# A change to a kernel

A Trainium2 kernel in raw Bass. Each change is traced through the code before it is run; then its result is given, and at the end why.

## The inputs

From the reference program:

~~~python
kernel_name = 'mk_decoder_preln_d4_seqx_r8_e74a7a'
~~~

The reference program's inputs, by name, type and shape:

~~~text
x: float32 [4, 512, 128]
ctx_1024: float32 [4, 32, 128]
mask_BxSxS2_bk0: bool [4, 512, 32]
mask_SxS2_ik1: int32 [512, 32]
L0_attn_ln1_g: float32 [128]
L0_attn_ln1_b: float32 [128]
L0_attn_wq: float32 [128, 128]
L0_attn_wk: float32 [128, 128]
L0_attn_wv: float32 [128, 128]
L0_attn_wo: float32 [128, 128]
L0_attn_ln2_g: float32 [128]
L0_attn_ln2_b: float32 [128]
L0_attn_w1: float32 [128, 512]
L0_attn_w2: float32 [512, 128]
L0_xattn_Wq: float32 [128, 128]
L0_xattn_Wkv: float32 [128, 256]
L0_xattn_Wproj: float32 [128, 128]
L0_xattn_bproj: float32 [128]
L0_ffn_gate_w: float32 [128, 8]
L0_ffn_gate_b: float32 [8]
L0_ffn_w1: float32 [8, 128, 1024]
L0_ffn_b1: float32 [8, 1024]
L0_ffn_w2: float32 [8, 512, 128]
L0_ffn_b2: float32 [8, 128]
L1_attn_rms_weight: float32 [128]
L1_attn_w_A: float32 [128, 128]
L1_attn_b_A: float32 [128]
L1_attn_w_x: float32 [128, 128]
L1_attn_w_sidegate: float32 [128, 128]
L1_attn_w_output: float32 [128, 128]
L1_attn_w_o: float32 [128, 128]
L1_xattn_Wq: float32 [128, 128]
L1_xattn_Wk: float32 [128, 128]
L1_xattn_Wv: float32 [128, 128]
L1_ffn_norm1_w: float32 [128]
L1_ffn_w1: float32 [512, 128]
L1_ffn_act_scale: float32 [1]
L1_ffn_act_bias: float32 [1]
L1_ffn_norm2_w: float32 [512]
L1_ffn_w2: float32 [128, 512]
L2_attn_qkv_w: float32 [3072, 128]
L2_attn_z_w: float32 [1024, 128]
L2_attn_b_w: float32 [8, 128]
L2_attn_a_w: float32 [8, 128]
L2_attn_conv_w: float32 [3072, 1, 4]
L2_attn_dt_bias: float32 [8]
L2_attn_A_log: float32 [8]
L2_attn_norm_w: float32 [128]
L2_attn_out_w: float32 [128, 1024]
L2_xattn_Wq: float32 [128, 128]
L2_xattn_bq: float32 [128]
L2_xattn_Wk: float32 [128, 128]
L2_xattn_bk: float32 [128]
L2_xattn_Wv: float32 [128, 128]
L2_xattn_bv: float32 [128]
L2_xattn_Wo: float32 [128, 128]
L2_xattn_bo: float32 [128]
L2_ffn_gate_w: float32 [64, 128]
L2_ffn_w_gate: float32 [64, 96, 128]
L2_ffn_w_up: float32 [64, 96, 128]
L2_ffn_w_down: float32 [64, 128, 96]
L3_attn_Wq: float32 [128, 128]
L3_attn_bq: float32 [128]
L3_attn_Wk: float32 [128, 128]
L3_attn_bk: float32 [128]
L3_attn_Wv: float32 [128, 128]
L3_attn_bv: float32 [128]
L3_attn_Wo: float32 [128, 128]
L3_attn_bo: float32 [128]
L3_attn_gamma: float32 [128]
L3_attn_beta: float32 [128]
L3_xattn_Wq: float32 [128, 128]
L3_xattn_bq: float32 [128]
L3_xattn_Wk: float32 [128, 128]
L3_xattn_bk: float32 [128]
L3_xattn_Wv: float32 [128, 128]
L3_xattn_bv: float32 [128]
L3_xattn_Wo: float32 [128, 128]
L3_xattn_bo: float32 [128]
L3_ffn_Wm: float32 [1536, 128]
L3_ffn_Wp: float32 [128, 1536]
L3_ffn_Wc1: float32 [32, 128]
L3_ffn_Wc2: float32 [1536, 32]
~~~

## The kernel

This version passes the check below. Parts that the changes do not touch are left out, as marked.

~~~python
import itertools
from contextlib import ExitStack, contextmanager
import numpy as np
import concourse.bass as bass
from concourse import mybir
ALU = mybir.AluOpType
ACT = mybir.ActivationFunctionType
AX = mybir.AxisListType
F32 = mybir.dt.float32
F32R = mybir.dt.float32r
BF16 = mybir.dt.bfloat16
I32 = mybir.dt.int32
B, S, D, M = 4, 512, 128, 32
T = B * S
P = 128
NT, TB = T // P, S // P
# ... lines 17 to 23 stand in the diff
def zero(nc):
    nc.clear_and_free_semaphores(counted)
    nc.all_engine_barrier()
    counted.clear()
@contextmanager
def stage(nc, names):
    sems = {n: nc.alloc_semaphore(f"{n}_{nc.next_id()}") for n in names.split()}
    with nc.Block() as block:
        yield block, sems
    counted.extend(sems.values())
    if len(counted) > 80:
# ... lines 35 to 47 left out
def norm(nc, k, src, dst, eps, inner=None, scaled=None, onto=None):
    with ExitStack() as mem, stage(nc, "centred squared var ln inv used ratio ln2 inv2 chain") as (block, s):
        sb = lambda n, w: mem.enter_context(nc.sbuf_tensor(f"{n}_{nc.next_id()}", [P, w], F32))
# ... lines 51 to 111 left out
def l0_attention(nc, k, x, y, a, res):
    names = ("centred squared var ln inv gained y_ready a_ready k_tok v_tok q_feat kv den proj k_min k_exp k_phi v_copy q_min q_exp q_phi "
             "kv_mask log rec_ready o_ready done zeroed")
    with ExitStack() as mem, stage(nc, names) as (block, s):
        sb = lambda n, w: mem.enter_context(nc.sbuf_tensor(f"{n}_{nc.next_id()}", [P, w], F32))
# ... lines 117 to 121 left out
        def _(pool):
            zeros = k.big[:, 0:SORTED * D]
            nc.gpsimd.memset(zeros, 0.0).then_inc(s["zeroed"], 1)
            pool.wait_ge(s["zeroed"], 1)
            for rows in k.sorted_rows:
                pool.dma_start(rows.rearrange("(n p) d -> p n d", p=P), zeros.rearrange("p (n d) -> p n d", d=D)).then_inc(k.cleared, 16)
# ... lines 128 to 261 left out
def l0_lookup_mlp(nc, k, res, y, x):
    C = 4
    N = B * C
    names = "centred squared var ln inv h_ready added up rounded limited grid act down done chain"
    with ExitStack() as mem, stage(nc, names) as (block, s):
        sb = lambda n, w: mem.enter_context(nc.sbuf_tensor(f"{n}_{nc.next_id()}", [P, w], F32))
# ... lines 268 to 388 left out
def cross_attention(nc, k, x, y, q, pre, names, biased, mask=None, terms=(), spare=False):
    G, scale = 4, HD ** -0.5
# ... lines 391 to 394 left out
    with ExitStack() as mem, stage(nc, sems) as (block, s):
        sb = lambda n, w, dt=F32: mem.enter_context(nc.sbuf_tensor(f"{n}_{nc.next_id()}", [P, w], dt))
# ... lines 397 to 416 left out
        def _(pe):
# ... lines 418 to 477 left out
            def add_up(b):
# ... lines 479 to 489 left out
                mm.then_inc(s["values"], 1)
# ... lines 491 to 517 left out
        def _(act):
# ... lines 519 to 545 left out
            for j in range(B + 1):
                if j < B:
                    act.wait_ge(s["scored"], j + 1)
                    after(act, s["values"], j - 1)
# ... lines 550 to 560 left out
        def _(dve):
            own = k.w["own_head"].unsqueeze(1).unsqueeze(3).broadcast_to([P, B, G, M])
# ... lines 563 to 566 left out
            def maximum(b):
# ... lines 568 to 571 left out
                for half in range(2):
                    src = k.all_ps[:, (4 + 2 * half) * S:(6 + 2 * half) * S].rearrange("p (c t h m) -> p c t h m", c=2, t=TB, m=M)
                    dst = most[b % 2][:, :].rearrange("p (t c r) -> p c t r", t=TB, c=G)[:, 2 * half:2 * half + 2, :, 0:G]
                    ins = nc.vector.tensor_reduce(dst, src, AX.X, ALU.max)
# ... lines 576 to 581 left out
            def normalise(b):
                dve.wait_ge(s["rec"], b + 1)
                dve.wait_ge(s["values"], b + 1)
# ... lines 585 to 589 left out
            nc.vector.tensor_copy(crep[:, :].rearrange("p (b r m) -> p b r m", b=B, r=G),
                                  k.ctx.rearrange("p (b m) -> p b m", b=B).unsqueeze(2).broadcast_to([P, B, G, M])).then_inc(s["repeated"], 1)
# ... lines 592 to 597 left out
            nc.vector.tensor_tensor(kbig[:, :].rearrange("p (b h m) -> p b h m", b=B, h=G),
                                    keys.rearrange("p (b m) -> p b m", b=B).unsqueeze(2).broadcast_to([P, B, G, M]), own, ALU.mult).then_inc(s["k_spread"], 1)
            for e, term in zip(put, terms):
                nc.vector.tensor_scalar(e[:, :].rearrange("p (h m) -> p h m", h=G), ident.unsqueeze(1).broadcast_to([P, G, M]),
# ... lines 602 to 604 left out
            else:
                nc.vector.tensor_copy(own4[:, :].rearrange("p (h d) -> p h d", h=G), ident[:, 0:G].unsqueeze(2).broadcast_to([P, G, HD])).then_inc(s["consts"], 1)
            scaled(0)
            nc.vector.tensor_scalar(minus[:, :].rearrange("p (h m) -> p h m", h=G), ident[:, 0:G].unsqueeze(2).broadcast_to([P, G, M]),
# ... lines 609 to 611 left out
            if biased:
                vals = p[1][:, 0:S]
                nc.vector.tensor_tensor(vals.rearrange("p (b e) -> p b e", b=B), seen[1].rearrange("p (b e) -> p b e", b=B),
                                        k.w[pre + "bv"].unsqueeze(1).broadcast_to([P, B, P]), ALU.add).then_inc(s["v_added"], 1)
                dve.wait_ge(s["v_added"], 1)
            nc.vector.tensor_tensor(vbig[:, :].rearrange("p (n e) -> p n e", e=M), vals.rearrange("p (n e) -> p n e", e=M),
                                    pick.unsqueeze(1).broadcast_to([P, B * G, M]), ALU.mult).then_inc(s["v_spread"], 1)
# ... lines 619 to 650 left out
def three(nc, out, w_, data, cur, start, stop):
    (dh, dl), (ph, pl) = data, w_
    nc.tensor.matmul(out, pl, dh[:, cur], start=start, stop=False)
    nc.tensor.matmul(out, ph, dl[:, cur], start=False, stop=False)
# ... lines 655 to 681 stand in the diff
        ring = lambda n: k.big[:, N * P + n % SLOTS * W_COLS:][:, 0:W_COLS]
        found = lambda t, i: k.big[:, N * P + SLOTS * W_COLS + (t * 2 + i) * P:][:, 0:P]
        sg, h = (lambda n, c: a[:, n % 2 * S + c * P:][:, 0:P]), (lambda n, c: a[:, 2 * S + n % 2 * S + c * P:][:, 0:P])
        xc, small, spots = k.ps[0:B], (k.ps[4], k.ps[7]), k.ps[5:7]
        gate_bank, up_bank, down_bank = (lambda n: k.ps[2 * (n % 2)]), (lambda n: k.ps[2 * (n % 2) + 1]), (lambda n: k.ps[5 + n % 2][:, 0:P])
        by8 = lambda m: m.rearrange("p (t e) -> p t e", e=G)
        mine = lambda m, g, w_=G: m[:, blocks[g][0] * w_:(blocks[g][-1] + 1) * w_]
        @block.sync
        def _(sp):
            def fetch(n):
                g = group_of(n)
# ... lines 693 to 695 left out
                sp.dma_start(ring(n), k.ap["experts"][bass.ds(row, P), :]).then_inc(s[f"w_{n % SLOTS}"], 16)
            def bring(g):
                sp.wait_ge(s[f"scattered_{g}"], 16 * 2 * len(blocks[g]))
                for lo, hi, loaded in ((0, FOUR, "x_first"), (FOUR, limits[0], "x_in_0")) if g == 0 else ((0, limits[g], f"x_in_{g}"),):
# ... lines 700 to 712 stand in the diff
                g = group_of(n)
                sp.wait_ge(s["evicted"], n + 1)
# ... lines 715 to 727 stand in the diff
                    pool.wait_ge(s["normed"], t // TB + 1)
                    for i in range(2):
                        nc.gpsimd.indirect_dma_start(out=rows_in[g], out_offset=bass.IndirectOffsetOnAxis(where[:, i * NT + t:][:, 0:1], 0), in_=y[:, sl(t, P)], in_offset=None).then_inc(s[f"scattered_{g}"], 16)
            for g, bs in enumerate(blocks):
                for slot in range(4):
                    pool.wait_ge(s[f"stored_{slot}"], 16 * len(range(slot, firsts[g + 1], 4)))
                for t in bs:
                    for i in range(2):
                        nc.gpsimd.indirect_dma_start(out=found(t, i), out_offset=None, in_=rows_out[g], in_offset=bass.IndirectOffsetOnAxis(where[:, i * NT + t:][:, 0:1], 0)).then_inc(s[f"got_{t // TB}"], 16)
        @block.tensor
        def _(pe):
# ... lines 739 to 742 left out
            def score(g):
                pe.wait_ge(s["cg_ready"], 1)
                for t in blocks[g]:
                    mm = nc.tensor.matmul(small[g][:, sl(t, G)], x[:, sl(t, P)], cg[:, :], start=True, stop=True)
                mm.then_inc(s["logits"], 1)
            def place(g):
                n = len(blocks[g])
# ... lines 750 to 752 left out
                for i in range(n):
                    later = oh[g][:, sl(i, G)].unsqueeze(1).broadcast_to([P, n - i, G])
                    mm = nc.tensor.matmul(by8(spots[g][:, (i + 1) * G:(n + 1) * G]), k.ones, later, start=False, stop=i == n - 1)
                mm.then_inc(s["positions"], 1)
            def turn(q):
                after(pe, s["laid"], q)
                for n in range(FOUR * q, min(FOUR * q + FOUR, N)):
                    pe.wait_ge(s["x_first" if n < FOUR else f"x_in_{group_of(n)}"], 16)
# ... lines 761 to 775 left out
            def down(n):
                pe.wait_ge(s["hidden"], C * (n + 1))
                after(pe, s["evicted"], n - 1)
                for c in range(C):
                    mm = nc.tensor.matmul(down_bank(n), h(n, c), ring(n)[:, sl(2 * C + c, P)], start=c == 0, stop=c == C - 1)
                mm.then_inc(s["down"], 1)
            def flip(b):
                pe.wait_ge(s["weighed"], b // 2 + 1)
                after(pe, s["flat"], b)
                for i in range(TB):
                    mm = nc.tensor.transpose(k.ps[7][0:G, sl(i, P)], w8[:, sl(TB * b + i, G)], k.ident)
                mm.then_inc(s["flipped"], 1)
            def join(b):
                pe.wait_ge(s["mixed"], b + 1)
                pe.wait_ge(s["flat"], B)
                pe.wait_ge(s["bias_in"], 16)
                after(pe, s["done"], b)
                nc.tensor.matmul(k.ps[7], b2[0:G, :], w8t[0:G, sl(b)], start=True, stop=False)
                for i in range(TB):
# ... lines 795 to 807 stand in the diff
                if n % FOUR == 1 and n // FOUR + 1 < turns:
                    turn(n // FOUR + 1)
                if n < N:
                    inner(n)
                if n:
                    down(n - 1)
                if n in (2, 4, 6, 8):
# ... lines 815 to 821 stand in the diff
            def square(b):
                act.wait_ge(s["centred"], b + 1)
                after(act, s["summed"], b - 1)
# ... lines 825 to 831 stand in the diff
            def exponents(g):
                act.wait_ge(s["shifted"], g + 1)
                nc.scalar.activation(mine(d, g, G), mine(d, g, G), ACT.Exp).then_inc(s["exps"], 1)
            def lay(q):
                act.wait_ge(s["turned"], q + 1)
                n = min(FOUR, N - FOUR * q) * P
                nc.scalar.activation(xt[:, q % 2 * S:][:, 0:n], k.ps[4][:, 0:n], ACT.Copy).then_inc(s["laid"], 1)
            def flat(b):
                act.wait_ge(s["flipped"], b + 1)
                nc.scalar.activation(w8t[0:G, sl(b)], k.ps[7][0:G, :], ACT.Copy).then_inc(s["flat"], 1)
# ... lines 842 to 852 stand in the diff
                if n % FOUR == 1 and n // FOUR + 1 < turns:
                    lay(n // FOUR + 1)
                if n in (3, 5, 7, 9):
# ... lines 856 to 862 left out
        def _(dve):
            link = Chain(dve, s["chain"])
            def sum_squares(b):
                dve.wait_ge(s["squared"], b + 1)
                nc.vector.tensor_reduce(var[:, sl(b, TB)], sq[:, sl(b % 2)].rearrange("p (t d) -> p t d", d=D), AX.X, ALU.add).then_inc(s["summed"], 1)
            def choose(g):
                n = len(blocks[g])
# ... lines 870 to 873 left out
                link(nc.vector.tensor_tensor(logit, by8(mine(small[g], g)), r.unsqueeze(2).broadcast_to([P, n, G]), ALU.mult))
                link(nc.vector.tensor_tensor(logit, logit, k.w["L0_ffn_gate_b"].unsqueeze(1).broadcast_to([P, n, G]), ALU.add))
                this, other = logit.unsqueeze(3).broadcast_to(wide), logit.unsqueeze(2).broadcast_to(wide)
                before = k.w["before8"].rearrange("p (i j) -> p i j", j=G).unsqueeze(1).broadcast_to(wide)
                pair4 = lambda m: m[:, 0:n * G * G].rearrange("p (t i j) -> p t i j", i=G, j=G)
                nc.vector.tensor_tensor(pair4(gt), other, this, ALU.is_gt)
# ... lines 880 to 882 left out
                link(nc.vector.tensor_reduce(mine(rank, g), gt[:, 0:n * G * G].rearrange("p (a j) -> p a j", j=G), AX.X, ALU.add))
                nc.vector.tensor_scalar(oh[g][:, 0:n * G], mine(rank, g), 2.0, None, ALU.is_lt).then_inc(s["chosen"], 1)
            def normed(b):
                rs = var[:, sl(b, TB)].unsqueeze(2).broadcast_to([P, TB, D])
                tokens = lambda m: m.rearrange("p (t d) -> p t d", d=D)
                nc.vector.tensor_tensor(tokens(y[:, sl(b)]), tokens(xc[b]), rs, ALU.mult).then_inc(s["normed"], 1)
            def pick(dst, g, values):
                n = len(blocks[g])
                half = lambda i: sel[:, i * n * G:(i + 1) * n * G]
                for i in range(2):
                    ins = nc.vector.scalar_tensor_tensor(out=half(i), in0=mine(rank, g), scalar=float(i), in1=values, op0=ALU.is_equal, op1=ALU.mult)
                    if i:
                        link(ins)
                lo = blocks[g][0]
                return nc.vector.tensor_reduce(dst[:, :].rearrange("p (i t) -> p i t", i=2)[:, :, lo:lo + n], sel[:, 0:2 * n * G].rearrange("p (i t e) -> p i t e", i=2, e=G), AX.X, ALU.add)
            def locate(g):
                n, lim = len(blocks[g]), limits[g]
                counts = spots[g][:, n * G:(n + 1) * G]
                square8 = lambda m: m[:, :].rearrange("p (i j) -> p i j", j=G)
# ... lines 902 to 909 stand in the diff
                link(nc.vector.scalar_tensor_tensor(out=by8(at[:, 0:n * G]), in0=tiled, scalar=float(P), in1=by8(spots[g][:, 0:n * G]), op0=ALU.mult, op1=ALU.add))
                link(pick(spot, g, at[:, 0:n * G]))
                lo = blocks[g][0]
# ... lines 913 to 919 stand in the diff
                n = len(blocks[g])
                link(nc.vector.tensor_reduce(mine(mx, g, 1), by8(mine(lg, g)), AX.X, ALU.max))
                nc.vector.tensor_tensor(by8(mine(d, g)), by8(mine(lg, g)), mine(mx, g, 1).unsqueeze(2).broadcast_to([P, n, G]), ALU.subtract).then_inc(s["shifted"], 1)
            def weigh(g):
                n = len(blocks[g])
                dve.wait_ge(s["exps"], g + 1)
                link(nc.vector.scalar_tensor_tensor(out=mine(d, g), in0=mine(rank, g), scalar=2.0, in1=mine(d, g), op0=ALU.is_lt, op1=ALU.mult))
                link(nc.vector.tensor_reduce(mine(tot, g, 1), by8(mine(d, g)), AX.X, ALU.add))
                link(nc.vector.reciprocal(mine(tot, g, 1), mine(tot, g, 1)))
                nc.vector.tensor_tensor(by8(mine(w8, g)), by8(mine(d, g)), mine(tot, g, 1).unsqueeze(2).broadcast_to([P, n, G]), ALU.mult).then_inc(s["weighed"], 1)
                dve.wait_ge(s["weighed"], g + 1)
# ... lines 931 to 948 left out
                    link(nc.vector.tensor_scalar(cur, found(t, 0), share[:, t:t + 1], None, ALU.mult))
                    mixed = nc.vector.scalar_tensor_tensor(out=cur, in0=found(t, 1), scalar=share[:, NT + t:][:, 0:1], in1=cur, op0=ALU.mult, op1=ALU.add)
                mixed.then_inc(s["mixed"], 1)
# ... lines 952 to 967 stand in the diff
                    hidden(n)
                if n:
                    evict(n - 1)
                if n in MIX_AT:
# ... lines 972 to 980 stand in the diff
    sems = ("centred squared var ln inv y_ready a_ready mixed keys values kcopied vcopied gates value sig driven gated proj summed "
            "q_ps q scores shifted exps weights turned copied out done chain")
    with ExitStack() as mem, stage(nc, sems) as (block, s):
        sb = lambda n, w_, p=P: mem.enter_context(nc.sbuf_tensor(f"{n}_{nc.next_id()}", [p, w_], F32))
        sq, rs, ts, fg, sd, gt, h = ([sb(n, S) for _ in range(2)] for n in ("sq", "rs", "ts", "fg", "sd", "gt", "h"))
        kt, v, p, mx = sb("kt", B * M), sb("v", B * D, M), [sb("p", 2 * TB * M) for _ in range(2)], sb("mx", 8 * TB)
# ... lines 987 to 997 left out
        def _(pe):
# ... lines 999 to 1016 left out
            def project_out(b):
# ... lines 1018 to 1020 left out
                after(pe, s["summed"], b)
                nc.tensor.matmul(out_bank, k.w["L1_attn_w_o"], h[b % 2][:, :], start=True, stop=True).then_inc(s["proj"], 1)
            def centre_again(b):
                pe.wait_ge(s["summed"], b + 1)
# ... lines 1025 to 1034 left out
            def queries(b):
                pe.wait_ge(s["y_ready"], B + b + 1)
                pe.wait_ge(s["summed"], B)
# ... lines 1038 to 1052 left out
            def outputs(b):
# ... lines 1054 to 1056 left out
                nc.tensor.matmul(sum_bank[b % 2], v[:, sl(b, D)], pt[b % 2][:, :], start=True, stop=True).then_inc(s["out"], 1)
# ... lines 1058 to 1060 left out
            for b in range(B):
                mm = nc.tensor.matmul(out_bank[0:M, sl(b, D)], k.ctx[:, sl(b, M)], k.w["L1_xattn_Wv"], start=True, stop=True)
            mm.then_inc(s["values"], 1)
# ... lines 1064 to 1100 left out
        def _(act):
# ... lines 1102 to 1114 left out
            def sigmoids(b):
                after(act, s["gated"], b - 1)
                for j, (dst, bias) in enumerate(((sd, 0.0), (fg, k.w["L1_attn_b_A"]), (gt, 0.0))):
# ... lines 1118 to 1131 left out
            def queries(b):
                act.wait_ge(s["q_ps"], b + 1)
                nc.scalar.activation(a[:, sl(b)], q_bank[b % 2], ACT.Copy, scale=D ** -0.5).then_inc(s["q"], 1)
# ... lines 1135 to 1145 left out
            act.wait_ge(s["values"], 1)
# ... lines 1147 to 1177 left out
        def _(dve):
# ... lines 1179 to 1198 left out
            def add(b):
                dve.wait_ge(s["proj"], b + 1)
                dve.wait_ge(s["mixed"], b + 1)
                nc.vector.tensor_tensor(x[:, sl(b)], x[:, sl(b)], out_bank, ALU.add).then_inc(s["summed"], 1)
# ... lines 1203 to 1205 left out
            def shift(pair):
# ... lines 1207 to 1244 left out
def layer5(nc, k, x, y, a):
    F, C, U, TU = 512, 4, NT // 2, 2
# ... lines 1247 to 1250 left out
    with ExitStack() as mem, stage(nc, names) as (block, s):
        sb = lambda n, w_, dt=F32: mem.enter_context(nc.sbuf_tensor(f"{n}_{nc.next_id()}", [P, w_], dt))
# ... lines 1253 to 1333 left out
        def _(act):
# ... lines 1335 to 1339 left out
            def invert(g):
                act.wait_ge(s["summed"], 2 * (g + 1))
# ... lines 1342 to 1399 left out
        def _(dve):
            link = Chain(dve, s["chain"])
            def weighted(b):
# ... lines 1403 to 1408 left out
                nc.vector.tensor_reduce(ss1[:, sl(b, TB)], tiles(sq[b % 2][:, :]), AX.X, ALU.add).then_inc(s["summed"], 1)
# ... lines 1410 to 1487 left out
def layer8(nc, k, x, y, a):
    G, F, PAIRS, R, LAG = 64, 96, B // 2, 3, 3
# ... lines 1490 to 1493 left out
    N = len(units)
    names = ("centred squared var ln inv y_ready y_high y_low w_high w_low gate up silu even odd h high low down done logits shifted exps turned stored chain rep_0 rep_1 rep_2")
    table = nc.dram_tensor(f"routing_{nc.next_id()}", (G, T), F32).ap()
    with ExitStack() as mem, stage(nc, names) as (block, s):
        sb = lambda n, w_, dt=F32: mem.enter_context(nc.sbuf_tensor(f"{n}_{nc.next_id()}", [P, w_], dt))
# ... lines 1499 to 1513 left out
        loads, last = [0] * R, []
# ... lines 1515 to 1518 left out
        def _(sp):
# ... lines 1520 to 1526 left out
            for q in range(N // 2):
# ... lines 1528 to 1534 left out
                for e, lo, hi in rows_of(j):
                    sp.dma_start(dst[lo:hi, :], table[e:e + 1, tokens].broadcast_to([hi - lo, 2 * S])).then_inc(s[f"rep_{q % R}"], 16)
        @block.gpsimd
        def _(pool):
# ... lines 1539 to 1549 left out
            for m in range(N // 2):
                n = 2 * m + 1
                pool.wait_ge(s["silu"], n + 1)
                pool.wait_ge(s[f"rep_{m % R}"], last[m])
# ... lines 1554 to 1646 left out
        def _(dve):
# ... lines 1648 to 1656 left out
            def shift(pair):
# ... lines 1658 to 1661 left out
                nc.vector.tensor_tensor(tile(sc[:, sl(pair)]), logits, most.unsqueeze(2).broadcast_to([P, HALF, G]), ALU.subtract).then_inc(s["shifted"], 1)
# ... lines 1663 to 1715 left out
            for m in range(N // 2):
                dve.wait_ge(s["silu"], 2 * m + 1)
                dve.wait_ge(s[f"rep_{m % R}"], last[m])
# ... lines 1719 to 1738 left out
        sb = lambda n, w_, dt=F32: mem.enter_context(nc.sbuf_tensor(f"{n}_{nc.next_id()}", [P, w_], dt))
# ... lines 1740 to 1758 left out
def delta_rule(nc, k, x, y, bufs, g, beta, nbeta, gam, ngam, rest, tot, HH):
# ... lines 1760 to 1776 left out
    with stage(nc, names) as (block, s):
# ... lines 1778 to 1831 left out
        def _(pool):
            def whole(i):
# ... lines 1834 to 1837 left out
                nc.gpsimd.tensor_tensor(d, d, tap_of(i)[:, :, c:], ALU.add).then_inc(s["whole"], 1)
# ... lines 1839 to 1862 left out
            for slot, u, phase, n in steps():
# ... lines 1864 to 1868 left out
                elif phase == KEEP:
                    pool.wait_ge(s["ed"], nth(u, n))
                    pairs4 = heads4(ex[:, sl(n)])
                    nc.gpsimd.affine_select(out=pairs4, in_=pairs4, pattern=[[0, GH], [1, P]], compare_op=ALU.is_ge, fill=0.0,
                                            base=0, channel_multiplier=-1).then_inc(s["kept"], 1)
# ... lines 1874 to 1878 left out
                elif phase == MASK:
                    pool.wait_ge(s["ea"], nth(u, 1))
                    after(pool, s["y"], rise(u - 1, 3))
                    for j in range(4):
                        rows = sl(j, C32)
                        after(pool, s["masked"], 4 * u + j)
                        nc.gpsimd.affine_select(out=heads8(nt)[rows], in_=heads8(ea[u])[rows, :, rows], pattern=[[0, HH], [1, C32]],
                                                compare_op=ALU.is_gt, fill=0.0, base=0, channel_multiplier=-1).then_inc(s["masked"], 1)
# ... lines 1887 to 1908 left out
        def _(pe):
# ... lines 1910 to 1955 left out
            for slot, u, phase, n in steps():
# ... lines 1957 to 1970 left out
                elif phase == KK:
                    pe.wait_ge(s["whole"], CHANS * (u // 2 + 1))
# ... lines 1973 to 2206 left out
        def _(dve):
# ... lines 2208 to 2238 left out
                    link(nc.vector.tensor_copy(after_r, k.w["after"]))
# ... lines 2240 to 2254 left out
            for slot, u, phase, n in steps():
# ... lines 2256 to 2317 left out
                elif phase == SCALE_O:
                    dve.wait_ge(s["inv"], nth(u, n))
                    o = heads4(at[u][:, sl(n)])
                    nc.vector.tensor_tensor(o, o, rstd_[:, sl(n, GH)].unsqueeze(2).broadcast_to([P, GH, P]), ALU.mult).then_inc(s["normed"], 1)
# ... lines 2322 to 2328 left out
def causal_attention(nc, k, x, y, a):
    GROUPS, UNITS, KEEP, LAG = 4, 16, 4, 3
# ... lines 2331 to 2337 left out
    with ExitStack() as mem, stage(nc, names) as (block, s):
        sb = lambda n, w, dt=F32: mem.enter_context(nc.sbuf_tensor(f"{n}_{nc.next_id()}", [P, w], dt))
# ... lines 2340 to 2354 left out
        def _(pool):
# ... lines 2356 to 2373 left out
            for u in range(B * UNITS):
                for p in range(2):
                    pool.wait_ge(s["weights"], 2 * u + p + 1)
                    diagonal = pt[u % KEEP][:, sl(p, 2 * S)].rearrange("p (g q) -> p g q", g=2)[:, :, 0:P]
                    nc.gpsimd.affine_select(out=diagonal, in_=diagonal, pattern=[[0, 2], [1, P]], compare_op=ALU.is_ge, fill=0.0,
                                            base=0, channel_multiplier=-1).then_inc(s["kept"], 1)
# ... lines 2380 to 2382 left out
        def _(pe):
# ... lines 2384 to 2402 left out
            def project_v(b):
                pe.wait_ge(s["q_out"], GROUPS * (b + 1))
# ... lines 2405 to 2441 left out
            def values(u):
                b, m = divmod(u, UNITS)
                j, c = divmod(m, TB)
                w = (TB - c) * P
                pe.wait_ge(s["kept"], 2 * (u + 1))
                if m % 8 == 0:
                    after(pe, s["copied"], u // 8)
                if m == 0:
                    pe.wait_ge(s["v_spread"], b + 1)
                for g in range(GROUPS):
                    mm = nc.tensor.matmul(k.ps[6][sl(g, 32), c * P:], vj[b % 2][:, c * S + (4 * g + j) * 32:][:, 0:32], pt[u % KEEP][:, g * S:][:, 0:w],
                                          start=m % 8 == 0, stop=m % 8 == 7, tile_position=(0, 32 * g))
                mm.then_inc(s["summed"], 1)
            def shift_sums(half):
                pe.wait_ge(s["copied"], half + 1)
                pe.wait_ge(s["q_shifted"], GROUPS * min((half + 1) // 2 + 1, B))
# ... lines 2458 to 2485 left out
            for u in range(B * UNITS + LAG):
                b, m = divmod(u, UNITS)
                if u < B * UNITS:
                    if m % TB == 0:
                        pe.wait_ge(s["q_shifted"], u // TB + 1)
                    if m == 0:
                        pe.wait_ge(s["k_own"] if b < 2 else s["k_own_late"], GROUPS * (b % 2 + 1))
# ... lines 2493 to 2585 left out
        def _(dve):
            def add_rows(b):
                dve.wait_ge(s["v_ps"], b + 1)
                nc.vector.tensor_tensor(a[:, sl(b)].rearrange("p (t e) -> p t e", t=TB), k.ps[6].rearrange("p (t e) -> p t e", t=TB),
                                        k.w["L3_attn_bv"].unsqueeze(1).broadcast_to([P, TB, P]), ALU.add).then_inc(s["v_out"], 1)
            def most(b, n):
# ... lines 2592 to 2598 left out
                nc.vector.tensor_reduce(dst, src, AX.X, ALU.max).then_inc(s["most"], 1)
                if n == LOOKS - 1 or looks[n + 1][0] != i:
                    dve.wait_ge(s["most"], at + 1)
                    nc.vector.tensor_reduce(mx[b][:, sl(i, P)].rearrange("p (h e) -> p h e", e=8)[:, :, 0],
                                            part[:, i * 3 * H:(i * 3 + kind + 1) * H].rearrange("p (k h) -> p h k", h=H), AX.X, ALU.max).then_inc(s["m_ready"], 1)
            def shift(b):
# ... lines 2605 to 2608 left out
            def own_keys(b):
                dve.wait_ge(s["summed"], UNITS * (b - 1))
# ... lines 2611 to 2625 left out
            def copy_sums(half):
                dve.wait_ge(s["summed"], 8 * (half + 1))
# ... lines 2628 to 2674 left out
def layer11(nc, k, x, y, a):
    F, R, K, CAND, ROUNDS = 1536, 32, 512, 32, 6
    C, FEW = F // P, K // P
    wm, wp = k.big[:, 0:F], k.big[:, F:2 * F]
    per_step = "up act down out pooled r_ps r scores shifted exps counts reached turned count total decided".split()
    with ExitStack() as mem:
        sb = lambda n, w_, dt=F32, p=P: mem.enter_context(nc.sbuf_tensor(f"{n}_{nc.next_id()}", [p, w_], dt))
# ... lines 2682 to 2688 left out
        base, trial, digit = sb("base", 1, I32), sb("trial", 1, I32), sb("digit", 1, I32)
        total = sb("total", T)
        kth = base[:, :].bitcast(F32)
        sems = ("centred squared var ln inv y_ready up act pooled_ps pooled r_ps r scores negated exps counts reached down copied added stored "
                "placed same total decided chain")
        with stage(nc, sems) as (block, s):
# ... lines 2695 to 2707 left out
            def _(pool):
                nc.gpsimd.tensor_copy(same[:, :], k.w["same_batch"]).then_inc(s["same"], 1)
                for b in range(B):
                    pool.wait_ge(s["copied"], b + 1)
                    pool.wait_ge(s["placed"], b + 1)
                    nc.gpsimd.tensor_tensor(total[:, sl(b)], x[:, sl(b)], a[:, sl(b)], ALU.add).then_inc(s["added"], 1)
            @block.tensor
            def _(pe):
# ... lines 2716 to 2761 left out
                for n in range(ROUNDS):
                    pe.wait_ge(s["counts"], n + 1)
# ... lines 2764 to 2766 left out
                pe.wait_ge(s["counts"], ROUNDS + 1)
# ... lines 2768 to 2803 left out
            def _(dve):
# ... lines 2805 to 2820 left out
                for n in range(ROUNDS):
                    at = k.candidate[:, 0:1] if n == 0 else trial[:, :]
                    link(nc.vector.tensor_scalar(m[:, :], p[:, :], at.bitcast(F32), None, ALU.is_ge, ALU.add, accum_out=c1[:, :]))
                    nc.vector.tensor_scalar(hit_bf[:, :], c1[:, :], float(K), None, ALU.is_ge).then_inc(s["counts"], 1)
# ... lines 2825 to 2831 left out
                    nc.vector.tensor_tensor(base[:, :], base[:, :], digit[:, :], ALU.bitwise_or).then_inc(s["placed"], 1)
                dve.wait_ge(s["placed"], ROUNDS)
# ... lines 2834 to 2837 left out
                nc.vector.tensor_scalar(seen[:, 0:1], c1[:, :], 1.0 / (CAND * B * K), None, ALU.mult).then_inc(s["counts"], 1)
                dve.wait_ge(s["total"], 1)
                nc.vector.tensor_scalar(going[:, :], tiny[0][:, 0:1], 0.7, None, ALU.is_ge).then_inc(s["decided"], 1)
                dve.wait_ge(s["decided"], 1)
        def map_pe(pe, s, blocks):
            N = B * blocks
            def down(n):
# ... lines 2845 to 2848 left out
                nc.tensor.matmul(k.ps[4 + b % 2][:, :], wp[:, sl(c, P)], h[:, sl(n % 2)], start=c == 0, stop=c == blocks - 1).then_inc(s["down"], 1)
            for n in range(N):
                after(pe, s["act"], n - 3)
                nc.tensor.matmul(k.ps[n % 4][:, :], wm[:, sl(n % blocks, P)], y[:, sl(n // blocks)], start=True, stop=True).then_inc(s["up"], 1)
# ... lines 2853 to 2855 left out
        def map_act(act, s, blocks):
            for n in range(B * blocks):
                b, c = divmod(n, blocks)
# ... lines 2859 to 2861 left out
        def map_dve(dve, s, link, blocks):
            for b in range(B):
                dve.wait_ge(s["down"], blocks * (b + 1))
# ... lines 2865 to 2871 left out
        def mark(dve, link, sem):
            link(nc.vector.tensor_scalar(m[:, :], p[:, :], kth, None, ALU.is_gt, ALU.add, accum_out=c1[:, :]))
            link(nc.vector.tensor_scalar(c2[:, :], c1[:, :], -1.0, float(K), ALU.mult, ALU.add))
            link(nc.vector.tensor_scalar(eq[:, :], p[:, :], kth, None, ALU.is_equal))
            link(nc.vector.tensor_tensor_scan(cum[:, :], k.ones[:, 0:1].broadcast_to([P, F]), eq[:, :], 0.0, ALU.mult, ALU.add))
# ... lines 2877 to 2883 left out
        def choose_pe(pe, s):
# ... lines 2885 to 2890 left out
            for n in range(ROUNDS):
                pe.wait_ge(s["counts"], n + 1)
                nc.tensor.matmul(k.ps[7][:, 0:1], k.w["same_batch"], hit[:, :], start=True, stop=True).then_inc(s["reached"], 1)
            pe.wait_ge(s["counts"], ROUNDS + 1)
# ... lines 2895 to 2900 left out
        def choose_dve(dve, s, link):
            dve.wait_ge(s["r_ps"], 1)
            nc.vector.tensor_scalar(r1[:, :].rearrange("r (b c) -> r b c", b=B), k.ps[6][0:3 * R, 0:B].unsqueeze(2).broadcast_to([3 * R, B, CAND]),
# ... lines 2904 to 2907 left out
            link(nc.vector.tensor_reduce(c1[:, :], p[:, :], AX.X, ALU.max))
            nc.vector.tensor_scalar(p[:, :], p[:, :], c1[:, :], None, ALU.subtract).then_inc(s["shifted"], 1)
            dve.wait_ge(s["exps"], 1)
            link(nc.vector.tensor_reduce(c1[:, :], p[:, :], AX.X, ALU.add))
            link(nc.vector.reciprocal(c1[:, :], c1[:, :]))
            link(nc.vector.tensor_scalar(p[:, :], p[:, :], c1[:, :], None, ALU.mult))
            link(nc.vector.memset(base[:, :], 0))
            for n in range(ROUNDS):
                link(nc.vector.tensor_tensor(trial[:, :], base[:, :], k.candidate[:, n:n + 1], ALU.bitwise_or))
                link(nc.vector.tensor_scalar(m[:, :], p[:, :], trial[:, :].bitcast(F32), None, ALU.is_ge, ALU.add, accum_out=c1[:, :]))
                nc.vector.tensor_scalar(hit[:, :], c1[:, :], float(K), None, ALU.is_ge).then_inc(s["counts"], 1)
# ... lines 2919 to 2921 left out
                link(nc.vector.tensor_tensor(base[:, :], base[:, :], digit[:, :], ALU.bitwise_or))
            mark(dve, link, s["counts"])
# ... lines 2924 to 2926 left out
            link(nc.vector.tensor_reduce(seen[:, 0:1], history[:, :], AX.X, ALU.add))
# ... lines 2928 to 2932 left out
            nc.vector.tensor_scalar(going[:, :], k.ps[0][:, 0:1], 0.7, None, ALU.is_ge).then_inc(s["decided"], 1)
        with stage(nc, " ".join(f"{n}_{i}" for i in (2, 3) for n in per_step) + " chain marked mask_turned begun ended stored") as (block, s):
# ... lines 2935 to 2937 left out
            def _(pe):
                with pe.If(pe.value_load(flag, min_val=0, max_val=1) == 1):
                    pe.wait_ge(s["marked"], 1)
                    turn_mask(s["mask_turned"])
                    pe.wait_ge(s["begun"], 1)
# ... lines 2943 to 2948 left out
            def _(act):
                with act.If(act.value_load(flag, min_val=0, max_val=1) == 1):
                    act.wait_ge(s["begun"], 1)
# ... lines 2952 to 2960 left out
            def _(dve):
                link = Chain(dve, s["chain"])
                with dve.If(dve.value_load(flag, min_val=0, max_val=1) == 1):
# ... lines 2964 to 2970 left out
                    nc.vector.tensor_copy(y[:, :], a[:, :]).then_inc(s["begun"], 1)
                    dve.wait_ge(s["begun"], 1)
# ... lines 2973 to 2980 left out
def program(nc, ap, out, cols, first, last):
    counted.clear()
    with ExitStack() as mem:
        sb = lambda n, w, dt=F32, p=P: mem.enter_context(nc.sbuf_tensor(n, [p, w], dt))
# ... lines 2985 to 2995 left out
        k.mean, k.ones, k.heads, k.ident = k.w["mean"], k.w["ones"], k.w["head_mask"], k.w["ident"]
        k.eps = {e: k.w["eps"][:, i:i + 1] for i, e in enumerate(EPSILONS)}
        k.ap = ap
        k.spare = pack[:, cols["L0_attn_wq"][0]:cols["L0_attn_w2"][0] + cols["L0_attn_w2"][1]]
# ... lines 3000 to 3006 stand in the diff
        k.level_masks = sb("level_masks", ap["level_masks"].shape[1], mybir.dt.uint8)[:, :]
        masks_raw = ap["level_masks"].shape[1]
        k.candidate = sb("candidate", 6, I32)
        k.ident_bf = sb("ident_bf", P, BF16)[:, :]
        with stage(nc, "loaded masks chain") as (block, s):
            @block.sync
            def _(sp):
# ... lines 3014 to 3016 left out
                sp.dma_start(a[:, 0:S].bitcast(I32), ap["mask2"]).then_inc(s["masks"], 16)
                sp.dma_start(k.candidate[:, :], ap["candidate"]).then_inc(s["masks"], 16)
                sp.dma_start(y[:, 0:masks_raw].bitcast(I32), ap["level_masks"]).then_inc(s["masks"], 16)
# ... lines 3020 to 3022 left out
            def _(dve):
                link = Chain(dve, s["chain"])
                dve.wait_ge(s["masks"], 64)
                link(nc.vector.tensor_copy(k.level_masks, y[:, 0:masks_raw].bitcast(I32)))
                dve.wait_ge(s["loaded"], 32)
                link(nc.vector.tensor_copy(k.ident_bf, k.ident))
                link(nc.vector.tensor_copy(a[:, S:2 * S], a[:, 0:S].bitcast(I32)))
                link(nc.vector.tensor_scalar(k.mask2, a[:, S:2 * S], 0.0, 125.0, ALU.not_equal, ALU.mult))
        for n in range(first, last):
# ... lines 3032 to 3042 left out
def layer0(nc, k, x, y, a):
    with nc.sbuf_tensor(f"res_{nc.next_id()}", [P, T], F32) as res:
        l0_attention(nc, k, x, y, a, res)
        l0_lookup_mlp(nc, k, res, y, x)
def more_parts(parts, f, vec, kblocks, rows):
    hd = np.arange(P) // HD
    parts["head_rows"] = np.concatenate([(4 * c + np.arange(P)[:, None] // M == hd[None]) * 1.0 for c in range(4)], axis=1)
    parts["ctx"] = f("ctx_1024").reshape(B * M, D).T
    kv = f("L0_xattn_Wkv")
    for n, w in (("Wq", f("L0_xattn_Wq")), ("Wk", kv[:, :D]), ("Wv", kv[:, D:]), ("Wproj", f("L0_xattn_Wproj")), ("bproj", vec(f("L0_xattn_bproj")))):
# ... lines 3053 to 3094 left out
def more_arrays(arrays, f, kblocks):
# ... lines 3096 to 3106 left out
    arrays["big2"] = np.concatenate([f("L2_ffn_" + n).reshape(-1, D).T for n in ("w_gate", "w_up")]
                                    + [kblocks(f("L2_ffn_w_down").transpose(0, 2, 1).reshape(-1, D))], axis=1)
# ... lines 3109 to 3114 left out
def layout(inputs):
# ... lines 3116 to 3119 left out
    rows = lambda v: np.broadcast_to(v.reshape(1, -1), (P, v.size))
    hd = np.arange(P) // HD
    parts["centre"] = np.eye(P) - 1.0 / P
    parts["mean"] = np.full((P, P), 1.0 / P)
# ... lines 3124 to 3139 left out
    pack = np.concatenate([v.astype(np.float32) for v in parts.values()], axis=1)
    arrays = {"x": np.ascontiguousarray(f("x").reshape(T, D).T), "pack": pack}
    more_arrays(arrays, f, kblocks)
    return arrays, cols
def kernel(**inputs):
# ... lines 3145 to 3148 left out
    ap = {n: nc.dram_tensor(f"in_{n}", v.shape, mybir.dt.from_np(v.dtype), kind="ExternalInput").ap() for n, v in arrays.items()}
    out = nc.dram_tensor("out", (P, T), F32, kind="ExternalOutput").ap()
# ... lines 3151 to 3153 left out
~~~

## The check

Each version is built for the chip and then run in the instruction-level simulator with its race detector on. The run must end, and the outputs must be finite and agree with the reference within bounds. A version can fail by a data race, a semaphore race, a deadlock, NaN or inf, wrong values, a read of memory that it has not written, or a refusal by the build. The simulator fills memory that was never written with NaN and refuses most reads of bytes that still belong to an earlier tile.

## Change 1, to the kernel above

~~~diff
--- before.py
+++ after.py
@@ -17,7 +17,8 @@
 H, HD = 16, 8
 LN_EXP = "natural_log_exp_and_others"
 MAGIC = 12582912.0
-SORTED = (2 * 2 * S + 8 * (P - 1)) // P
+EXPERT_GROUPS = ((0, 1, 2, 3),)
+SORTED = (max(len(g) for g in EXPERT_GROUPS) * 2 * S + 8 * (P - 1)) // P
 counted = []
 class Kit:
     pass
@@ -655,27 +656,25 @@
     return nc.tensor.matmul(out, ph, dh[:, cur], start=False, stop=stop)
 def layer2(nc, k, x, y, a):
     G, C, SLOTS, FOUR, W_COLS = 8, 4, 4, 4, 12 * P + 8
-    GROUPS = ((0, 1), (2, 3))
-    blocks = [[TB * b + i for b in group for i in range(TB)] for group in GROUPS]
+    blocks = [[TB * b + i for b in group for i in range(TB)] for group in EXPERT_GROUPS]
     limits = [(len(bs) * 2 * P + G * (P - 1)) // P for bs in blocks]
-    firsts = [sum(limits[:g]) for g in range(len(GROUPS) + 1)]
+    firsts = [sum(limits[:g]) for g in range(len(EXPERT_GROUPS) + 1)]
     N, NB = firsts[-1], max(len(bs) for bs in blocks)
-    group_of = lambda n: max(g for g in range(len(GROUPS)) if firsts[g] <= n)
+    group_of = lambda n: max(g for g in range(len(EXPERT_GROUPS)) if firsts[g] <= n)
     turns = -(-N // FOUR)
-    MIX_AT = {n: b for b, n in zip(GROUPS[0], (36, 41))}
+    MIX_AT = {firsts[g + 1] + 13 + 5 * i: b for g, group in enumerate(EXPERT_GROUPS[:-1]) for i, b in enumerate(group)}
     names = ("bias_in counted numbered folded cg_ready zeroed centred squared summed rooted rs_ready logits chosen placed mapped normed exps shifted weighed "
              "positions turned laid gate up silu hidden down evicted flipped flat mixed joined done chain "
              "w_0 w_1 w_2 w_3 scattered_0 scattered_1 x_first x_in_0 x_in_1 stored_0 stored_1 stored_2 stored_3 got_0 got_1 got_2 got_3")
-    rows_in, rows_out = ([nc.dram_tensor(f"{n}_{g}_{nc.next_id()}", (limits[g] * P, D), F32).ap() for g in range(len(GROUPS))] for n in ("results", "unused"))
-    rows_out, rows_in = rows_in, k.sorted_rows
+    rows_in, rows_out = k.sorted_rows, [nc.dram_tensor(f"results_{nc.next_id()}", (n * P, D), F32).ap() for n in limits]
     with ExitStack() as mem, stage(nc, names) as (block, s):
         sb = lambda n, w_, dt=F32: mem.enter_context(nc.sbuf_tensor(f"{n}_{nc.next_id()}", [P, w_], dt))
         cg, sq, var, b2, w8t = sb("cg", G), sb("sq", 2 * S), sb("var", NT), sb("b2", P), sb("w8t", T)
         lg, d, rank, w8, mx, tot = (sb(n, c) for n, c in (("lg", NT * G), ("d", NT * G), ("rank", NT * G), ("w8", NT * G), ("mx", NT), ("tot", NT)))
         gt, eq, sel, at = sb("gt", NB * G * G), sb("eq", NB * G * G), sb("sel", 2 * NB * G), sb("at", NB * G)
         oh = [sb("oh", (len(bs) + 1) * G) for bs in blocks]
-        full, need, shift, base = sb("full", G * G), sb("need", G), sb("shift", G * G), sb("base", G)
-        whole, number, passed, expert = sb("whole", G + max(limits), I32), sb("number", G + max(limits)), sb("passed", max(limits) * G), sb("expert", max(limits))
+        full, need, shift, base = sb("full", G * NB), sb("need", G), sb("shift", G * G), sb("base", G)
+        whole, number, passed, expert = sb("whole", NB + max(limits), I32), sb("number", NB + max(limits)), sb("passed", max(limits) * G), sb("expert", max(limits))
         where, spot, first_row, share = sb("where", 2 * NT, I32), sb("spot", 2 * NT), sb("first_row", N, I32), sb("share", 2 * NT)
         xt, out, o = sb("xt", 2 * S), sb("out", 4 * P), sb("o", 2 * S)
         tile = lambda n: k.big[:, sl(n, P)]
@@ -700,13 +699,13 @@
                     dst = k.big[:, (firsts[g] + lo) * P:(firsts[g] + hi) * P].rearrange("p (n d) -> p n d", d=D)
                     sp.dma_start(dst, rows_in[g][lo * P:hi * P, :].rearrange("(n p) d -> p n d", p=P)).then_inc(s[loaded], 16)
             sp.dma_start(b2[0:G, :], k.ap["expert_bias"]).then_inc(s["bias_in"], 16)
-            sp.wait_ge(k.cleared, 16 * len(GROUPS))
+            sp.wait_ge(k.cleared, 16 * len(EXPERT_GROUPS))
             for n in range(SLOTS - 1):
                 fetch(n)
             bring(0)
             fetch(SLOTS - 1)
             for n in range(N):
-                if n == 10:
+                if n == 10 and len(EXPERT_GROUPS) > 1:
                     bring(1)
                 if n + SLOTS < N:
                     fetch(n + SLOTS)
@@ -715,13 +714,13 @@
                 sp.dma_start(rows_out[g][sl(n - firsts[g], P), :], out[:, sl(n % 4, P)]).then_inc(s[f"stored_{n % 4}"], 16)
         @block.gpsimd
         def _(pool):
-            nc.gpsimd.iota(whole[:, 0:G], pattern=[[P, G]], base=0, channel_multiplier=0).then_inc(s["counted"], 1)
-            nc.gpsimd.iota(whole[:, G:], pattern=[[1, max(limits)]], base=0, channel_multiplier=0).then_inc(s["counted"], 1)
+            nc.gpsimd.iota(whole[:, 0:NB], pattern=[[P, NB]], base=0, channel_multiplier=0).then_inc(s["counted"], 1)
+            nc.gpsimd.iota(whole[:, NB:], pattern=[[1, max(limits)]], base=0, channel_multiplier=0).then_inc(s["counted"], 1)
             pool.wait_ge(s["counted"], 2)
             nc.gpsimd.tensor_copy(number[:, :], whole[:, :]).then_inc(s["numbered"], 1)
             for bs, m in zip(blocks, oh):
                 nc.gpsimd.memset(m[:, len(bs) * G:], 0.0).then_inc(s["zeroed"], 1)
-            pool.wait_ge(k.cleared, 16 * len(GROUPS))
+            pool.wait_ge(k.cleared, 16 * len(EXPERT_GROUPS))
             for g, bs in enumerate(blocks):
                 pool.wait_ge(s["placed"], g + 1)
                 for t in bs:
@@ -795,13 +794,13 @@
                     mm = nc.tensor.matmul(k.ps[7][:, sl(i, P)], o[:, b % 2 * S + i * P:][:, 0:P], k.ident, start=False, stop=i == TB - 1)
                 mm.then_inc(s["joined"], 1)
             nc.tensor.matmul(k.ps[7][:, 0:G], k.w["centre"], k.w["L0_ffn_gate_w"], start=True, stop=True).then_inc(s["folded"], 1)
-            for g, group in enumerate(GROUPS):
+            for g, group in enumerate(EXPERT_GROUPS):
                 for b in group:
                     centre(b)
                 score(g)
-            for g in range(len(GROUPS)):
+            for g in range(len(EXPERT_GROUPS)):
                 place(g)
-            pe.wait_ge(s["placed"], len(GROUPS))
+            pe.wait_ge(s["placed"], len(EXPERT_GROUPS))
             pe.wait_ge(s["normed"], B)
             turn(0)
             for n in range(N + 1):
@@ -815,7 +814,7 @@
                     flip(n // 2 - 1)
                 if n - 1 in MIX_AT:
                     join(MIX_AT[n - 1])
-            for b in GROUPS[1]:
+            for b in EXPERT_GROUPS[-1]:
                 join(b)
         @block.scalar
         def _(act):
@@ -825,7 +824,7 @@
                 nc.scalar.activation(sq[:, sl(b % 2)], xc[b], ACT.Square).then_inc(s["squared"], 1)
             def invert(g):
                 r = mine(var, g, 1)
-                act.wait_ge(s["summed"], GROUPS[g][-1] + 1)
+                act.wait_ge(s["summed"], EXPERT_GROUPS[g][-1] + 1)
                 nc.scalar.activation(r, r, ACT.Ln, scale=1.0 / D, bias=k.eps[1e-5]).then_inc(s["rooted"], 1)
                 act.wait_ge(s["rooted"], g + 1)
                 nc.scalar.activation(r, r, ACT.Exp, scale=-0.5).then_inc(s["rs_ready"], 1)
@@ -842,11 +841,11 @@
             nc.scalar.preload_act_table_set(LN_EXP)
             act.wait_ge(s["folded"], 1)
             nc.scalar.activation(cg[:, :], k.ps[7][:, 0:G], ACT.Copy).then_inc(s["cg_ready"], 1)
-            for g, group in enumerate(GROUPS):
+            for g, group in enumerate(EXPERT_GROUPS):
                 for b in group:
                     square(b)
                 invert(g)
-            for g in range(len(GROUPS)):
+            for g in range(len(EXPERT_GROUPS)):
                 exponents(g)
             lay(0)
             for n in range(N):
@@ -902,8 +901,9 @@
                 if g == 0:
                     dve.wait_ge(s["numbered"], 1)
                 dve.wait_ge(s["positions"], g + 1)
-                link(nc.vector.tensor_tensor(square8(full), counts.unsqueeze(2).broadcast_to([P, G, G]), number[:, 0:G].unsqueeze(1).broadcast_to([P, G, G]), ALU.is_gt))
-                link(nc.vector.tensor_reduce(need[:, :], square8(full), AX.X, ALU.add))
+                begun = full[:, :].rearrange("p (e n) -> p e n", e=G)
+                link(nc.vector.tensor_tensor(begun, counts.unsqueeze(2).broadcast_to([P, G, NB]), number[:, 0:NB].unsqueeze(1).broadcast_to([P, G, NB]), ALU.is_gt))
+                link(nc.vector.tensor_reduce(need[:, :], begun, AX.X, ALU.add))
                 link(nc.vector.tensor_tensor(square8(shift), square8(k.w["before8"]), need[:, :].unsqueeze(1).broadcast_to([P, G, G]), ALU.mult))
                 link(nc.vector.tensor_reduce(base[:, :], square8(shift), AX.X, ALU.add))
                 tiled = base[:, :].unsqueeze(1).broadcast_to([P, n, G])
@@ -913,7 +913,7 @@
                 both = lambda m: m[:, :].rearrange("p (i t) -> p i t", i=2)[:, :, lo:lo + n]
                 nc.vector.tensor_copy(both(where), both(spot)).then_inc(s["placed"], 1)
                 starts = base[0:1, 1:G].unsqueeze(1).broadcast_to([1, lim, G - 1])
-                link(nc.vector.tensor_tensor(passed[0:1, 0:lim * (G - 1)].rearrange("p (n e) -> p n e", e=G - 1), number[0:1, G:G + lim].unsqueeze(2).broadcast_to([1, lim, G - 1]), starts, ALU.is_ge))
+                link(nc.vector.tensor_tensor(passed[0:1, 0:lim * (G - 1)].rearrange("p (n e) -> p n e", e=G - 1), number[0:1, NB:NB + lim].unsqueeze(2).broadcast_to([1, lim, G - 1]), starts, ALU.is_ge))
                 link(nc.vector.tensor_reduce(expert[0:1, 0:lim], passed[0:1, 0:lim * (G - 1)].rearrange("p (n e) -> p n e", e=G - 1), AX.X, ALU.add))
                 nc.vector.tensor_scalar(first_row[0:1, firsts[g]:firsts[g] + lim], expert[0:1, 0:lim], float(P), None, ALU.mult).then_inc(s["mapped"], 1)
             def shifted(g):
@@ -952,16 +952,16 @@
             def add(b):
                 dve.wait_ge(s["joined"], b + 1)
                 nc.vector.tensor_tensor(x[:, sl(b)], x[:, sl(b)], k.ps[7], ALU.add).then_inc(s["done"], 1)
-            for g, group in enumerate(GROUPS):
+            for g, group in enumerate(EXPERT_GROUPS):
                 for b in group:
                     sum_squares(b)
                 choose(g)
                 for b in group:
                     normed(b)
                 locate(g)
-            for g in range(len(GROUPS)):
+            for g in range(len(EXPERT_GROUPS)):
                 shifted(g)
-            for g in range(len(GROUPS)):
+            for g in range(len(EXPERT_GROUPS)):
                 weigh(g)
             for n in range(N + 1):
                 if n < N:
@@ -972,9 +972,9 @@
                     mix(MIX_AT[n])
                 if n - 2 in MIX_AT:
                     add(MIX_AT[n - 2])
-            for b in GROUPS[1]:
+            for b in EXPERT_GROUPS[-1]:
                 mix(b)
-            for b in GROUPS[1]:
+            for b in EXPERT_GROUPS[-1]:
                 add(b)
             dve.wait_ge(s["done"], B)
 def layers_3_and_4(nc, k, x, y, a):
@@ -3000,7 +3000,7 @@
         k.dead = pack[:, cols["L1_attn_w_A"][0]:cols["L1_ffn_norm2_w"][0]]
         k.big = sb("big", ap["big2"].shape[1])
         k.big_loaded = nc.alloc_semaphore("big_loaded")
-        k.sorted_rows = [nc.dram_tensor(f"sorted_{n}", (SORTED * P, D), F32).ap() for n in range(2)]
+        k.sorted_rows = [nc.dram_tensor(f"sorted_{n}", (SORTED * P, D), F32).ap() for n in range(len(EXPERT_GROUPS))]
         k.cleared = nc.alloc_semaphore("cleared")
         k.ctx = k.w["ctx"]
         k.mask0, k.mask2 = sb("mask0", T, mybir.dt.uint8)[:, :], sb("mask2", S, BF16)[:, :]
~~~

### Trace

1. The diff, in order.
 - Constants: `EXPERT_GROUPS = ((0, 1, 2, 3),)` replaces the two local groups, and `SORTED` is computed from it.
 - `layer2` setup: `blocks`, `limits`, `firsts`, `group_of`, `MIX_AT`, and the DRAM tensors for results and sorted rows.
 - SBUF tiles: `full`, `whole` and `number` are resized by `NB`. `gt`, `eq`, `sel`, `at`, `passed` and `expert` resize through `NB` or `limits`, and `oh` through `blocks`.
 - Sync: the `cleared` wait, and `bring(1)` becomes conditional.
 - Pool: the iota widths and the `cleared` wait.
 - PE: the loops over groups, the `placed` wait and the tail `join` loop.
 - Act: `invert` and the loops over groups.
 - DVE: `locate` uses `begun` and an `NB` offset, plus the group loops and the tail `mix`/`add` loops.
 - `program`: `k.sorted_rows` has one entry.

2. Numbers. `blocks[0]` holds 16 blocks, so `limits[0] = (16*256 + 8*127)//128 = 5112//128 = 39`. `SORTED` is (4096+1016)//128 = 39, which matches. `firsts = [0, 39]`, `N = 39` (formerly 46), `NB = 16`, `turns = 10`. The use of `k.big` is 39*128 + 4*1544 + 32*128 = 15264 columns, below the former 16160. The zero source in layer 0 grows to 4992 columns. Who else touches columns 2944 to 4992 of `k.big` in that stage lies in lines left out.

3. Are the thresholds in `locate` enough? An expert can now receive up to 2048 tokens, that is 16 tiles. `number[:, 0:NB]` holds 0, 128, ..., 1920, sixteen values. `begun` is [P, 8, 16] over `full` with 128 columns, and the reduction over X gives `need` [P, 8]. The tile numbers follow at `number[0:1, NB:NB + lim]`, columns 16 to 54 of 55. `counts` is `spots[0][:, 128:136]`, inside a bank of 512 columns and written by `place` up to `(n + 1) * G` = 136. One PSUM operand is read, which is legal on VectorE. Shapes and values hold.

4. PSUM: `score(0)` writes `small[0][:, sl(t, G)]` for t = 0..15, which is 128 columns of `k.ps[4]`. `turn(0)` rewrites that bank after `pe.wait_ge(s["placed"], 1)`, and `choose` precedes `placed` on DVE. Banks 0 to 3 are reused after `normed` reaches 4. Both are ordered.

5. DMA counts. `k.cleared` gets one DMA, and both waits ask for 16. `scattered_0` gets 16 blocks * 2 * 16 = 512, and `bring(0)` waits for 16*2*16 = 512. `stored_slot` waits for 16*len(range(slot, 39, 4)): 160, 160, 160, 144, which equals the stores per slot. `bring(1)` is off, and `group_of(n)` is 0 for every n, so the only load semaphores that `bring` uses are `x_first` and `x_in_0`. These close.

6. SBUF growth: `gt` and `eq` add 4 KiB, the rest roughly 1.7 KiB. The total cannot be formed from the printed lines.

7. Act: `invert(0)` waits `summed` >= `EXPERT_GROUPS[0][-1] + 1` = 4. `square(b)` uses `after(act, s["summed"], b - 1)`. DVE issues `sum_squares` 0 to 3 before `choose(0)`, so all four increments arrive. `exponents(0)` waits `shifted` >= 1, and one `shifted(0)` runs. These counts agree.

8. Which waits still count the old pairs? In DVE, `for g in range(len(EXPERT_GROUPS)): weigh(g)` runs once. The printed body has one `.then_inc(s["weighed"], 1)`, followed by `dve.wait_ge(s["weighed"], g + 1)`, with g = 0 asking for 1. That numbering fixes one increment per group, so the final value is 1. The consumer is the PE function `flip(b)`, with the unchanged line `pe.wait_ge(s["weighed"], b // 2 + 1)`.
 - n = 2: `flip(0)` waits for 1, met.
 - n = 4: `flip(1)` waits for 1, met, and `after(pe, s["flat"], 1)` is met by `flat(0)` on Act.
 - n = 6: `flip(2)` waits for 2//2+1 = 2. Formerly `weigh(1)` supplied it. Now nothing does.
 PE stops there, after `inner(6)` and `down(5)`.

9. Can anything later release it? DVE goes on to `hidden`/`evict` until it needs a matmul that PE has not issued. Act stops on gate results of a later n, or on `flipped` for `flat(2)`. Sync stops on `evicted`. None increments `weighed`, so all engines wait for ever.

10. The tail, briefly. `MIX_AT` is empty because `EXPERT_GROUPS[:-1]` is empty. DVE now runs `mix` 0, 1, 2, 3 and then `add` 0 to 3, while `join(1)` on PE has `after(pe, s["done"], b)` and needs `add(0)`. `o` has two slots, `b % 2 * S`. `mix(3)` refills the slot that `join(1)` must still read, yet `join(1)` cannot run before `add(0)`, which stands after `mix(3)`. If the unseen head of `mix` waits on `joined`, this is a second cycle. If not, it is an unordered overwrite. Formerly `add(0)` and `add(1)` ran inside the loop before the tail. This place comes long after n = 6 and is never reached.

11. Weighing. The stall at `flip(2)` is certain on every schedule, because the semaphore is asked for 2 and only ever gets 1. It comes before the tail fault. The possible overlap in layer 0 and the space growth rest on unseen lines and carry little weight. The forecast is a hang with PE waiting on `weighed` at n = 6.

Verdict before the run: it deadlocks (chance of passing: 2 in 100).

### Result

The version deadlocked.

~~~text
DeadlockException: Deadlock detected!
simulate(): machine quiescent with 6 timeline(s) still parked — deadlock:
  The program has branches, so an instruction said to be still to come may never run.
  Core 0: PE is stuck at I-2642 (EventSemaphore, just before kernel.py:785): weighed_1442 (Sem197) is 1 and must be >= 2. Everything found on this core that adds to it has run; DVE I-3714 (TensorTensor, kernel.py:929) is the last in program order.
  Core 0: ACT is stuck at I-3410 (Activation, kernel.py:840): flipped_1452 (Sem207) is 2 and must be >= 3. PE I-2646 (Matmult, kernel.py:785) would add 1, but comes 4 instructions after I-2642, where PE is stuck; 1 more instruction would add to it.
  Core 0: DVE is stuck at I-3813 (EventSemaphore, just before kernel.py:938): up_1447 (Sem202) is 7 and must be >= 8. PE I-2658 (Matmult, kernel.py:773) would add 1, but comes 13 instructions after I-2642, where PE is stuck; 31 more instructions would add to it.
  Core 0: SP is stuck at I-1685 (TensorLoad, kernel.py:694): down_1450 (Sem205) is 6 and must be >= 7. PE I-2664 (Matmult, kernel.py:779) would add 1, but comes 18 instructions after I-2642, where PE is stuck; 32 more instructions would add to it.
  Core 0: PL is stuck at I-2335 (EventSemaphore, just before kernel.py:735): stored_0_1467 (Sem222) is 32 and must be >= 160. SP I-1735 (DMACopy, kernel.py:714) would add 16, but comes 19 instructions after I-1685, where SP is stuck; 7 more instructions would add to it.
~~~

## Trying a fix

Step 8 found it: PE at I-2642 needs `weighed` at 2 for `flip(2)`, but it stays 1 after its sole increment. A repair must count expert groups. Step 10's tail order, likely the next stall, is mended too: `add(b - 1)` follows `mix(b)`.

~~~diff
--- before.py
+++ after.py
@@ -780,5 +780,5 @@
                 mm.then_inc(s["down"], 1)
             def flip(b):
-                pe.wait_ge(s["weighed"], b // 2 + 1)
+                pe.wait_ge(s["weighed"], sum(b > group[-1] for group in EXPERT_GROUPS) + 1)
                 after(pe, s["flat"], b)
                 for i in range(TB):
@@ -975,6 +975,7 @@
             for b in EXPERT_GROUPS[-1]:
                 mix(b)
-            for b in EXPERT_GROUPS[-1]:
-                add(b)
+                if b > EXPERT_GROUPS[-1][0]:
+                    add(b - 1)
+            add(EXPERT_GROUPS[-1][-1])
             dve.wait_ge(s["done"], B)
 def layers_3_and_4(nc, k, x, y, a):
~~~

All four flips now ask `weighed` for 1, which the single `weigh(0)` supplies. In the tail, `add(0)` precedes `mix(2)` and `add(1)` precedes `mix(3)`, so each slot of `o` has been read before its refill and `join` gets its `done` count. No space is added. The left-out heads of `mix` and `place`, and later users of `k.big`, are the remaining risk; a pass is more likely than not. Chance of passing: 83 in 100.

The patched version passed the check.

The run confirms the two hunks together; neither was tested alone, and the patched version was not run on a chip. They cure the fault: `flip` asks for the number of its group. The new tail lets `mix` run one batch ahead of `add`. What the two slots of `o` rule out is `mix(3)` before `add(0)`, since `join(1)` must read its slot first and waits for `add(0)`. They would allow `mix(2)` before `add(0)` if `mix(2)` came after `join(0)`, so the patch orders that pair somewhat more than the slots need. That the old tail would stall rests partly on the left-out lines of `mix`.

## Why change 1 failed

A wait must ask for a count that its increments can reach. `weighed` is added to once per group, so its threshold is the group's place in `EXPERT_GROUPS` plus one. In the passing kernel `GROUPS = ((0, 1), (2, 3))` protected the line, since `b // 2` was the group's index. The rule comes from the code and the message. A chip would hang too: the Trainium skill's page on debugging hangs names an unsatisfiable semaphore wait as a usual cause.

The trace in hindsight. The forecast was right, and step 8 decided it. Its counts of `inner(6)` and `down(5)` agree with `up` at 7 and `down` at 6.

Step 9 is false in "Sync stops on `evicted`". It is stuck at a load at line 694, in `fetch`, with `down` at 6 where 7 is asked for; that wait stands in left-out lines.

Step 10 names a second fault that no run showed. The patched version does not have it, since it calls `add(b - 1)` after each later `mix(b)`. Whether it would be a cycle or an overwrite rests on the left-out part of `mix`. The step is false in calling the overwrite unordered: `mix(3)` stands before `add(0)` on DVE and `join(1)` waits for `add(0)`, so `join(1)` would always read the slot after its refill and take wrong values.

The space sum and the zero source in layer 0, left open in the trace, caused no failure: the patched version keeps the same tile sizes and the same `SORTED`, and it passed.

To carry over. When a change alters how many groups a loop runs over, list every wait on a semaphore that is incremented once per group and recompute its threshold, above all where the group number is written as arithmetic such as `b // 2`.
